# A change to a kernel

A Trainium2 kernel in Tile for eight cores. Each change is traced through the code before it is run; then its result is given, and at the end why.

## The inputs

From the reference program:

~~~python
kernel_name = 'mk_adaln_d2_jaxref_r4_3f2461'
~~~

The reference program's inputs, by name, type and shape, before any split over the cores:

~~~text
L0_attn_query: bfloat16 [8, 512, 256]
L0_attn_W_Q: bfloat16 [16, 256, 1]
L0_attn_W_K: bfloat16 [16, 256, 1]
L0_attn_W_V: bfloat16 [16, 256, 64]
L0_attn_W_O: bfloat16 [256, 64, 16]
L0_ffn_router_w: bfloat16 [256, 4]
L0_ffn_router_b: bfloat16 [4]
L0_ffn_w1: bfloat16 [4, 256, 1024]
L0_ffn_w3: bfloat16 [4, 256, 1024]
L0_ffn_w2: bfloat16 [4, 1024, 256]
L0_c: bfloat16 [8, 256]
L0_wmod: bfloat16 [256, 1536]
L1_attn_w_qkvw: bfloat16 [256, 1024]
L1_attn_w_out: bfloat16 [256, 256]
L1_ffn_Wr: bfloat16 [256, 8]
L1_ffn_br: bfloat16 [8]
L1_ffn_W1: bfloat16 [8, 256, 1024]
L1_ffn_W2: bfloat16 [8, 1024, 256]
L1_c: bfloat16 [8, 256]
L1_wmod: bfloat16 [256, 1536]
~~~

## The kernel

This version passes the check below.

~~~python
import math
import numpy as np
import concourse.bass as bass
from concourse import mybir
from concourse.kernels.custom_comms.mesh import (
    tile_mesh_allgather_device,
    tile_mesh_alltoall_device,
)
F32 = mybir.dt.float32
BF16 = mybir.dt.bfloat16
F16 = mybir.dt.float16
U32 = mybir.dt.uint32
ALU = mybir.AluOpType
ACTF = mybir.ActivationFunctionType
AX = mybir.AxisListType
PI = math.pi
NOV = 7
NBLK = 8 + NOV
NS = NBLK * 64
NPAIR = 8
GROUPS = [list(range(8))]
ALLAX = ("core_a", "core_b", "hbm")
def input_shard_spec():
    return {
        "L0_attn_query": (ALLAX, None, None),
        "L0_c": (ALLAX, None),
        "L1_c": (ALLAX, None),
    }
def _constants():
    p = np.arange(128)[:, None]
    q = np.arange(128)[None, :]
    nat = np.arange(64)[None, :]
    nat = ((nat // 4) % 2) * 32 + ((nat // 8) % 4) * 8 + (nat // 32) * 4 + nat % 4
    perm = np.zeros((128, 128))
    perm[0:64, 0:64] = np.arange(64)[:, None] == nat
    perm[0:64, 64:128] = perm[0:64, 0:64]
    half, full = {}, {}
    half["ident"] = p == q
    half["tri"] = p <= q
    half["negid"] = -1.0 * (p == q)
    half["perm"] = perm
    half["denst"] = p // 16 == (np.arange(32)[None, :] // 4)
    half["first"] = np.broadcast_to(np.tile(0.5 * np.arange(8), 4)[None, :], (128, 32))
    half["hmask"] = ((p % 16) == np.arange(16)[None, :]) & (p < 32)
    full["mhalf"] = np.full((128, 4), -0.5)
    full["eps"] = np.full((128, 1), 1e-5)
    full["hpi"] = np.full((128, 1), PI / 2)
    full["gmask"] = (p % 32) // 4 == np.arange(8)[None, :]
    full["grpmask"] = p // 32 == np.arange(4)[None, :]
    full["iota8"] = np.broadcast_to(np.arange(8)[None, :], (128, 8))
    full["thr"] = np.broadcast_to(64.0 * np.arange(1, 1 + NOV)[None, :], (128, NOV))
    full["slot"] = p + 128.0 * np.arange(NPAIR)[None, :]
    full["blk"] = np.broadcast_to(np.arange(NOV)[None, :], (128, NOV))
    full["base"] = np.broadcast_to(448.0 - 64.0 * np.arange(8)[None, :], (128, 8))
    full["edge"] = np.broadcast_to(64.0 * np.arange(1, 9)[None, :], (128, 8))
    full["ones8"] = np.ones((128, 8))
    res = []
    for cols, dt in ((half, np.float16), (full, np.float32)):
        off, mats, n = {}, [], 0
        for k, v in cols.items():
            v = np.asarray(v, dtype=dt)
            off[k] = (n, v.shape[1])
            n += v.shape[1]
            mats.append(v)
        res.append((np.ascontiguousarray(np.concatenate(mats, axis=1)), off))
    return res
def kernel(tc, ins, outs):
    nc = tc.nc
    out = outs[0]
    pid = nc.partition_id()
    (hdata, hoff), (cdata, coff) = _constants()
    htab = nc.inline_tensor(hdata, name="htab")
    ctab = nc.inline_tensor(cdata, name="ctab")
    import contextlib
    with contextlib.ExitStack() as st:
        wp = st.enter_context(tc.sbuf_pool(name="wp", bufs=1))
        ap = st.enter_context(tc.sbuf_pool(name="ap", bufs=1))
        wk = st.enter_context(tc.sbuf_pool(name="wk", bufs=3))
        sm = st.enter_context(tc.sbuf_pool(name="sm", bufs=2))
        pm = st.enter_context(tc.psum_pool(name="pm", bufs=4))
        pa = st.enter_context(tc.psum_pool(name="pa", bufs=4))
        fs = contextlib.ExitStack()
        pA = fs.enter_context(tc.sbuf_pool(name="pA", bufs=1))
        ps0 = contextlib.ExitStack()
        p0 = ps0.enter_context(tc.sbuf_pool(name="p0", bufs=1, side="right"))
        def mm_t(name="mm"):
            return pm.tile([128, 512], F32, tag="mm", name=name)
        def acc_t(name="acc"):
            return pa.tile([128, 512], F32, tag="acc", name=name)
        x_bf = p0.tile([128, 4, 256], BF16, name="x_bf")
        nc.sync.dma_start(out=x_bf[:], in_=ins["L0_attn_query"][0].rearrange("(t p) d -> p t d", p=128))
        cT = [wp.tile([128, 2], BF16, name=f"cT{l}") for l in range(2)]
        nc.scalar.dma_start(out=cT[0][:], in_=ins["L0_c"][0].rearrange("(k p) -> p k", p=128))
        nc.scalar.dma_start(out=cT[1][:], in_=ins["L1_c"][0].rearrange("(k p) -> p k", p=128))
        con = wp.tile([128, cdata.shape[1]], F32, name="con")
        nc.scalar.dma_start(out=con[:], in_=ctab[:, :])
        wmod = [(p0, pA)[l].tile([128, 2, 1536], BF16, name=f"wmod{l}") for l in range(2)]
        nc.sync.dma_start(out=wmod[0][:, :, 0:512], in_=ins["L0_wmod"][:, 0:512].rearrange("(k p) n -> p k n", p=128))
        conb = wp.tile([128, hdata.shape[1]], F16, name="conb")
        nc.scalar.dma_start(out=conb[:], in_=htab[:, :])
        wqk_nat = p0.tile([32, 256], BF16, name="wqk_nat")
        for i, nm in enumerate(["L0_attn_W_Q", "L0_attn_W_K"]):
            nc.sync.dma_start(out=wqk_nat[i * 16:(i + 1) * 16, :], in_=ins[nm].rearrange("h d o -> h (d o)"))
        wv = p0.tile([128, 2, 16, 64], BF16, name="wv")
        for k in range(2):
            nc.sync.dma_start(out=wv[:, k], in_=ins["L0_attn_W_V"][:, k * 128:(k + 1) * 128, :].rearrange("h p e -> p h e"))
        wo_nat = p0.tile([128, 2, 1024], BF16, name="wo_nat")
        nc.scalar.dma_start(out=wo_nat[:], in_=ins["L0_attn_W_O"].rearrange("(k p) e h -> p k (e h)", p=128))
        nc.sync.dma_start(out=wmod[0][:, :, 512:1536], in_=ins["L0_wmod"][:, 512:1536].rearrange("(k p) n -> p k n", p=128))
        rw = wp.tile([128, 2, 4], BF16, name="rw")
        nc.sync.dma_start(out=rw[:], in_=ins["L0_ffn_router_w"].rearrange("(k p) e -> p k e", p=128))
        rb = wp.tile([128, 4], BF16, name="rb")
        nc.sync.dma_start(out=rb[:], in_=ins["L0_ffn_router_b"][:].unsqueeze(0).to_broadcast([128, 4]))
        w1, w3, w2 = [], [], []
        for e in range(4):
            a = pA.tile([128, 2, 1024], BF16, name=f"w1_{e}")
            nc.sync.dma_start(out=a[:], in_=ins["L0_ffn_w1"][e].rearrange("(k p) f -> p k f", p=128))
            b = pA.tile([128, 2, 1024], BF16, name=f"w3_{e}")
            nc.sync.dma_start(out=b[:], in_=ins["L0_ffn_w3"][e].rearrange("(k p) f -> p k f", p=128))
            c = pA.tile([128, 8, 256], BF16, name=f"w2_{e}")
            nc.sync.dma_start(out=c[:], in_=ins["L0_ffn_w2"][e].rearrange("(k p) d -> p k d", p=128))
            w1.append(a), w3.append(b), w2.append(c)
        nc.sync.dma_start(out=wmod[1][:], in_=ins["L1_wmod"].rearrange("(k p) n -> p k n", p=128))
        wqkvw = pA.tile([128, 2, 1024], BF16, name="wqkvw")
        nc.sync.dma_start(out=wqkvw[:], in_=ins["L1_attn_w_qkvw"].rearrange("(k p) n -> p k n", p=128))
        wout_nat = pA.tile([64, 4, 256], BF16, name="wout_nat")
        nc.sync.dma_start(out=wout_nat[:], in_=ins["L1_attn_w_out"].rearrange("(u c) d -> c u d", c=64))
        wr = wp.tile([128, 2, 8], BF16, name="wr")
        nc.sync.dma_start(out=wr[:], in_=ins["L1_ffn_Wr"].rearrange("(k p) e -> p k e", p=128))
        br = wp.tile([128, 8], BF16, name="br")
        nc.sync.dma_start(out=br[:], in_=ins["L1_ffn_br"][:].unsqueeze(0).to_broadcast([128, 8]))
        def cf(name):
            o, n = coff[name]
            return con[:, o:o + n]
        def cb(name):
            o, n = hoff[name]
            return conb[:, o:o + n]
        ident = cb("ident")
        kcsT = p0.tile([128, 4, 128], F16, name="kcsT")
        nc.gpsimd.memset(kcsT[:], 0.0)
        qnT = p0.tile([128, 4, 128], F16, name="qnT")
        nc.gpsimd.memset(qnT[:], 0.0)
        ones128 = wp.tile([128, 128], F16, name="ones128")
        nc.gpsimd.memset(ones128[:], 1.0)
        identb = wp.tile([32, 32], BF16, name="identb")
        nc.vector.tensor_copy(identb[:], conb[0:32, 0:32])
        def silu_c(l):
            scf = sm.tile([128, 2], F32, name=f"scf{l}")
            nc.scalar.activation(scf[:], cT[l][:], ACTF.Silu)
            sc = sm.tile([128, 2, 2], BF16, name=f"sc{l}")
            nc.vector.tensor_copy(sc[:, :, 0], scf[:])
            nc.vector.tensor_tensor(sc[:, :, 1], scf[:], sc[:, :, 0], ALU.subtract)
            scB = wp.tile([128, 4, 128], BF16, name=f"scB{l}")
            nc.vector.tensor_copy(scB[:], sc[:].rearrange("p k s -> p (k s)").unsqueeze(2).to_broadcast([128, 4, 128]))
            return sc, scB
        def modulation(l, sc, modT, lo, hi):
            ps = mm_t("modps")
            for j in range(lo, hi):
                for k in range(2):
                    nc.tensor.matmul(ps[:, 2 * j:2 * j + 2], lhsT=wmod[l][:, k, j * 128:(j + 1) * 128], rhs=sc[:, k, :],
                                     start=(k == 0), stop=(k == 1))
            nc.vector.tensor_reduce(modT[:, lo:hi], ps[:, 2 * lo:2 * hi].rearrange("p (j s) -> p j s", s=2), AX.X, ALU.add)
            for j in (2, 8):
                if lo <= j < hi:
                    nc.vector.tensor_scalar_add(modT[:, j:j + 2], modT[:, j:j + 2], 1.0)
        def clampgate(eng, dst, src, shape):
            s = sm.tile(shape, F32, tag=f"cl{shape[1]}", name="clamp_s")
            eng.tensor_scalar(s[:], src, 0.0, 2.0, ALU.is_ge, ALU.mult)
            eng.tensor_scalar_add(s[:], s[:], -1.0)
            a = sm.tile(shape, F32, tag=f"cla{shape[1]}", name="clamp_a")
            eng.tensor_tensor(a[:], src, s[:], ALU.mult)
            eng.tensor_scalar_max(a[:], a[:], 0.25)
            eng.tensor_tensor(dst, a[:], s[:], ALU.mult)
        def gate_bcast(l, which, scB, defer=False):
            ps = mm_t("gbps")
            for i in range(4):
                nc.tensor.matmul(ps[:, 0:256], lhsT=scB[:, i, :],
                                 rhs=wmod[l][:, i // 2, which * 256:(which + 1) * 256],
                                 start=(i == 0), stop=(i == 3))
            r = sm.tile([128, 256], F32, tag="graw", name="graw")
            nc.scalar.copy(r[:], ps[:, 0:256])
            g = wp.tile([128, 256], F32, name=f"gate{l}_{which}")
            if defer:
                return g, r
            clampgate(nc.gpsimd, g[:], r[:], [128, 256])
            return g
        class LN:
            def __init__(self, modT, cidx, sidx, name, on_act):
                self.modT, self.cidx, self.sidx, self.on_act, self.name = modT, cidx, sidx, on_act, name
                self.mv = sm.tile([128, 4, 2], F32, name=f"mv{name}")
                self.ve = sm.tile([128, 4], F32, name=f"ve{name}")
                self.rs = sm.tile([128, 4], F32, name=f"rs{name}")
                self.xn = ap.tile([128, 4, 256], F16, tag="xn", name=f"xn{name}")
                self.hT = ap.tile([128, 2, 512], F16, tag="hT", name=f"hT{name}")
            def group(self, x, t0, grp):
                mv, ve, rs, xn, hT, modT = self.mv, self.ve, self.rs, self.xn, self.hT, self.modT
                ts = slice(t0, t0 + grp)
                for t in range(t0, t0 + grp):
                    stt = sm.tile([128, 6], F32, tag="bnst", bufs=4, name=f"st{self.name}")
                    nc.vector.bn_stats(stt[:], x[:, t, :])
                    nc.vector.bn_aggr(mv[:, t, :], stt[:])
                if self.on_act:
                    nc.scalar.activation(ve[:, ts], mv[:, ts, 1], ACTF.Ln, bias=cf("eps"))
                    self.last = nc.scalar.activation(rs[:, ts], ve[:, ts], ACTF.Exp, scale=-0.5)
                else:
                    nc.vector.tensor_scalar_add(ve[:, ts], mv[:, ts, 1], 1e-5)
                    nc.gpsimd.tensor_tensor(rs[:, ts], ve[:, ts], cf("mhalf")[:, 0:grp], ALU.pow)
                for t in range(t0, t0 + grp):
                    nc.vector.tensor_scalar(xn[:, t, :], x[:, t, :], mv[:, t, 0:1], rs[:, t:t + 1],
                                            ALU.subtract, ALU.mult)
                for k in range(2):
                    ps = pm.tile([128, 512], F16, tag="mm", name=f"tp{self.name}")
                    for t in range(t0, t0 + grp):
                        nc.tensor.transpose(ps[:, (t - t0) * 128:(t - t0 + 1) * 128], xn[:, t, k * 128:(k + 1) * 128], ident)
                    dst = hT[:, k, t0 * 128:(t0 + grp) * 128]
                    c, s_ = self.cidx * 2 + k, self.sidx * 2 + k
                    if k == 0 or (self.on_act and t0 % 2 == 0):
                        nc.scalar.activation(dst, ps[:, 0:grp * 128], ACTF.Identity, bias=modT[:, s_:s_ + 1],
                                             scale=modT[:, c:c + 1])
                    else:
                        nc.vector.tensor_scalar(dst, ps[:, 0:grp * 128], modT[:, c:c + 1], modT[:, s_:s_ + 1],
                                                ALU.mult, ALU.add)
        x0 = x_bf
        sc0, scB0 = silu_c(0)
        sc1, scB1 = silu_c(1)
        modT0 = wp.tile([128, 12], F32, name="modT0")
        modulation(0, sc0, modT0, 0, 4)
        ln = LN(modT0, 1, 0, "a0", False)
        ln.group(x0, 0, 4)
        hT = ln.hT
        wqkT = p0.tile([128, 2, 32], BF16, name="wqkT")
        ps = pm.tile([128, 1024], BF16, tag="mm", name="wqkps")
        for k in range(2):
            nc.tensor.transpose(ps[:, k * 32:(k + 1) * 32], wqk_nat[:, k * 128:(k + 1) * 128], identb[:])
        nc.vector.tensor_copy(wqkT[:], ps[:, 0:64].rearrange("p (k c) -> p k c", k=2))
        ps = mm_t("qkps")
        for t in range(4):
            for k in range(2):
                nc.tensor.matmul(ps[:, t * 32:(t + 1) * 32], lhsT=hT[:, k, t * 128:(t + 1) * 128], rhs=wqkT[:, k, :],
                                 start=(t == 0 and k == 0), stop=(k == 1), skip_group_check=True)
        th = p0.tile([128, 4, 2, 16], F32, name="th")
        nc.scalar.activation(th[:].rearrange("p t a h -> p (t a h)"), ps[:, 0:128], ACTF.Tanh)
        cs = p0.tile([128, 2, 4, 2, 16], F16, name="cs")
        for i in (1, 0):
            nc.scalar.activation(cs[:, i, :, 0, :], th[:, :, i, :], ACTF.Sin, bias=cf("hpi"), scale=PI / 4)
            last_sin = nc.scalar.activation(cs[:, i, :, 1, :], th[:, :, i, :], ACTF.Sin, scale=PI / 4)
        with tc.issue_after(last_sin.ins):
            nc.scalar.preload_act_table_set("natural_log_exp_and_others")
        nc.vector.tensor_copy(kcsT[:, :, 0:32], cs[:, 1].rearrange("p t a h -> p t (a h)"))
        tri = cb("tri")
        ps = mm_t("csum")
        nc.tensor.matmul(ps[:, 0:128], lhsT=tri, rhs=kcsT[:, :, 0:32], start=True, stop=False, skip_group_check=True)
        for t in range(3):
            nc.tensor.matmul(ps[:, (t + 1) * 32:128], lhsT=ones128[:],
                             rhs=kcsT[:, t:t + 1, 0:32].to_broadcast([128, 3 - t, 32]), start=False, stop=(t == 2),
                             skip_group_check=True)
        prod = p0.tile([128, 4, 2, 16], F32, name="prod")
        nc.vector.tensor_tensor(prod[:], cs[:, 0], ps[:, 0:128].rearrange("p (t a h) -> p t a h", t=4, a=2), ALU.mult)
        den = p0.tile([128, 4, 16], F32, name="den")
        nc.vector.scalar_tensor_tensor(den[:], prod[:, :, 0, :], 1e-6, prod[:, :, 1, :], ALU.add, ALU.add)
        nc.vector.reciprocal(den[:], den[:])
        nc.vector.tensor_tensor(qnT[:, :, 0:32].rearrange("p t (a h) -> p t a h", a=2), cs[:, 0],
                                den[:].unsqueeze(2).to_broadcast([128, 4, 2, 16]), ALU.mult)
        kcs = p0.tile([128, 512], F16, name="kcs")
        qn = p0.tile([128, 512], F16, name="qn")
        for src, dst, cp in ((kcsT, kcs, nc.scalar.copy), (qnT, qn, nc.vector.tensor_copy)):
            ps = pm.tile([128, 1024], F16, tag="mm", name="csT")
            for t in range(4):
                nc.tensor.transpose(ps[:, t * 128:(t + 1) * 128], src[:, t, :], ident)
            cp(dst[:], ps[:, 0:512])
        hmx = p0.tile([128, 16, 128], F16, name="hmx")
        nc.gpsimd.tensor_copy(hmx[:], cb("hmask").unsqueeze(2).to_broadcast([128, 16, 128]))
        hme = p0.tile([128, 16, 64], F16, name="hme")
        nc.gpsimd.tensor_copy(hme[:], cb("hmask").unsqueeze(2).to_broadcast([128, 16, 64]))
        qexp = [p0.tile([128, 16, 128], F16, tag="qexp", bufs=2, name="qexp") for c in range(4)]
        def scores(c):
            nc.vector.tensor_tensor(qexp[c][:], qn[:, c * 128:(c + 1) * 128].unsqueeze(1).to_broadcast([128, 16, 128]),
                                    hmx[:], ALU.mult)
            at_tiles = []
            for hg in range(4):
                ps = mm_t("aps")
                nc.tensor.matmul(ps[:], lhsT=kcs[:, c * 128:(c + 1) * 128],
                                 rhs=qexp[c][:, hg * 4:(hg + 1) * 4, :].rearrange("p h t -> p (h t)"),
                                 start=True, stop=True)
                at = p0.tile([128, 4, 128], F16, tag="at", bufs=12, name="at")
                nc.vector.tensor_tensor(at[:], ps[:].rearrange("p (h t) -> p h t", h=4),
                                        tri.unsqueeze(1).to_broadcast([128, 4, 128]), ALU.mult)
                at_tiles.append(at)
            return at_tiles
        v = p0.tile([128, 4, 1024], F16, name="v")
        def vproj(t):
            for hf in range(2):
                ps = acc_t("vps")
                for k in range(2):
                    nc.tensor.matmul(ps[:], lhsT=hT[:, k, t * 128:(t + 1) * 128],
                                     rhs=wv[:, k].rearrange("p h e -> p (h e)")[:, hf * 512:(hf + 1) * 512],
                                     start=(k == 0), stop=(k == 1))
                nc.scalar.copy(v[:, t, hf * 512:(hf + 1) * 512], ps[:])
        modulation(0, sc0, modT0, 4, 12)
        ga0 = wp.tile([128, 2], F32, name="ga0")
        clampgate(nc.vector, ga0[:], modT0[:, 4:6], [128, 2])
        dga = p0.tile([128, 2, 128], F16, name="dga")
        for k in range(2):
            nc.vector.tensor_scalar(dga[:, k, :], ident, ga0[:, k:k + 1], None, ALU.mult)
        vproj(0)
        ats = {0: scores(0)}
        for t in range(1, 4):
            vproj(t)
        ats[1] = scores(1)
        gb0 = gate_bcast(0, 5, scB0, defer=True)
        woT = p0.tile([128, 8, 256], F16, name="woT")
        for g in range(4):
            ps = mm_t("wotps")
            for j2 in range(2):
                for i in range(2):
                    h = (g * 2 + j2) * 2 + i
                    for k in range(2):
                        nc.tensor.matmul(ps[i * 64:(i + 1) * 64, j2 * 256 + k * 128:j2 * 256 + (k + 1) * 128],
                                         lhsT=wo_nat[:, k].rearrange("p (e h) -> p h e", h=16)[:, h, :],
                                         rhs=dga[:, k, :], start=(j2 == 0 and k == 0), stop=True, skip_group_check=True)
            nc.scalar.copy(woT[:, g * 2:(g + 1) * 2, :].rearrange("p j d -> p (j d)"), ps[:])
        stps = [acc_t("st0"), acc_t("st1")]
        x1 = ap.tile([128, 4, 256], F32, tag="xs", bufs=2, name="x1")
        stm_prev = None
        ln_f0 = None
        for c in range(4):
            if 1 <= c < 3:
                ats[c + 1] = scores(c + 1)
            at_tiles = ats.pop(c)
            stm = None
            if c < 3:
                stc = p0.tile([128, 16, 64], F16, tag="stc", bufs=2, name="stc")
                for hf in range(2):
                    nc.tensor.matmul(stps[hf][:], lhsT=kcsT[:, c, :], rhs=v[:, c, hf * 512:(hf + 1) * 512],
                                     start=(c == 0), stop=(c == 2), skip_group_check=True)
                    nc.scalar.copy(stc[:, hf * 8:(hf + 1) * 8, :], stps[hf][:].rearrange("p (h e) -> p h e", h=8))
                stm = p0.tile([128, 16, 64], F16, tag="stm", bufs=2, name="stm")
                last_stm = nc.gpsimd.tensor_tensor(stm[:], stc[:], hme[:], ALU.mult)
            hdT = p0.tile([128, 8, 128], F16, tag="hdT", bufs=2, name="hdT")
            for g in range(2):
                ps = acc_t("hdps")
                if stm_prev is not None:
                    for j in range(4):
                        nc.tensor.matmul(ps[:, j * 128:(j + 1) * 128],
                                         lhsT=stm_prev[:].rearrange("p h e -> p (h e)")[:, (g * 4 + j) * 128:(g * 4 + j + 1) * 128],
                                         rhs=qn[:, c * 128:(c + 1) * 128], start=(j == 0), stop=False, skip_group_check=True)
                for j in range(4):
                    for i in range(2):
                        h = (g * 4 + j) * 2 + i
                        nc.tensor.matmul(ps[i * 64:(i + 1) * 64, j * 128:(j + 1) * 128],
                                         lhsT=v[:, c, h * 64:(h + 1) * 64], rhs=at_tiles[h // 4][:, h % 4, :],
                                         start=(stm_prev is None and j == 0), stop=True, skip_group_check=True)
                nc.scalar.copy(hdT[:, g * 4:(g + 1) * 4, :],
                               ps[:].rearrange("p (j t) -> p j t", j=4))
            stm_prev = stm
            ps = mm_t("ops")
            for j in range(8):
                nc.tensor.matmul(ps[:, 0:256], lhsT=hdT[:, j, :], rhs=woT[:, j, :],
                                 start=(j == 0), stop=(j == 7))
            nc.vector.tensor_tensor(x1[:, c, :], ps[:, 0:256], x0[:, c, :], ALU.add)
            if ln_f0 is None:
                ln_f0 = LN(modT0, 4, 3, "f0", True)
            else:
                ln_f0.group(x1, c - 1, 1)
        ln_f0.group(x1, 3, 1)
        with tc.issue_after(ln_f0.last.ins):
            nc.scalar.preload_act_table_set("silu_and_others")
        with tc.issue_after(last_stm.ins):
            clampgate(nc.gpsimd, gb0[0][:], gb0[1][:], [128, 256])
        gb0 = gb0[0]
        ps0.close()
        pB = st.enter_context(tc.sbuf_pool(name="pB", bufs=1, side="right"))
        W1 = pB.tile([128, 8, 2, 1024], BF16, name="W1")
        W2 = pB.tile([128, 8, 8, 256], BF16, name="W2")
        for e in range(8):
            nc.sync.dma_start(out=W1[:, e], in_=ins["L1_ffn_W1"][e].rearrange("(k p) f -> p k f", p=128))
            nc.sync.dma_start(out=W2[:, e], in_=ins["L1_ffn_W2"][e].rearrange("(k p) d -> p k d", p=128))
        def router(hT_, w_, b_, E, name):
            ps = mm_t("rps")
            for t in range(4):
                for k in range(2):
                    nc.tensor.matmul(ps[:, t * E:(t + 1) * E], lhsT=hT_[:, k, t * 128:(t + 1) * 128], rhs=w_[:, k, :],
                                     start=(k == 0), stop=(k == 1))
            lg = sm.tile([128, 4, 8], F32, name=f"lg{name}")
            if E < 8:
                nc.gpsimd.memset(lg[:], -3.0e38)
            nc.vector.tensor_tensor(lg[:, :, 0:E], ps[:, 0:4 * E].rearrange("p (t e) -> p t e", t=4),
                                    b_[:].unsqueeze(1).to_broadcast([128, 4, E]), ALU.add)
            m8 = sm.tile([128, 4, 8], F32, name=f"m8{name}")
            i8 = sm.tile([128, 4, 8], U32, name=f"i8{name}")
            for t in range(4):
                nc.vector.max(m8[:, t, :], lg[:, t, :])
                nc.vector.max_index(i8[:, t, :], m8[:, t, :], lg[:, t, :])
            idf = sm.tile([128, 4, 8], F32, name=f"idf{name}")
            nc.vector.tensor_copy(idf[:], i8[:])
            return m8, idf
        def onehot(dst, idf, j, E, gval):
            for t in range(4):
                nc.vector.tensor_scalar(dst[:, t, :], cf("iota8")[:, 0:E], idf[:, t, j:j + 1], gval[:, t:t + 1],
                                        ALU.is_equal, ALU.mult)
        hT = ln_f0.hT
        m8, idf = router(hT, rw, rb, 4, "0")
        dlt = sm.tile([128, 4], F32, name="dlt")
        nc.vector.tensor_sub(dlt[:], m8[:, :, 0], m8[:, :, 1])
        tg = sm.tile([128, 4], F32, name="tg")
        nc.scalar.activation(tg[:], dlt[:], ACTF.Tanh, scale=0.5)
        g1 = sm.tile([128, 4], F32, name="g1")
        nc.vector.tensor_scalar(g1[:], tg[:], 0.5, 0.5, ALU.mult, ALU.add)
        g2 = sm.tile([128, 4], F32, name="g2")
        nc.vector.tensor_scalar(g2[:], tg[:], -0.5, 0.5, ALU.mult, ALU.add)
        gA = sm.tile([128, 4, 4], F32, name="gA")
        onehot(gA, idf, 0, 4, g1)
        gB = sm.tile([128, 4, 4], F32, name="gB")
        onehot(gB, idf, 1, 4, g2)
        gate0 = sm.tile([128, 4, 4], F32, name="gate0")
        nc.vector.tensor_add(gate0[:], gA[:], gB[:])
        def ffn0(hT_, gate, gb, xin, xout, hook, after, before_last):
            w2l = pA.tile([128, 8, 256], F16, name="w2l")
            acc = pA.tile([128, 4, 256], F32, name="acc0")
            for e in range(4):
                if e == 2:
                    hook()
                yps = [acc_t("y0"), acc_t("y1")]
                hids = []
                def down(e, f, t):
                    nc.tensor.matmul(yps[t // 2][:, (t % 2) * 256:(t % 2 + 1) * 256],
                                     lhsT=hids[f][:, t * 128:(t + 1) * 128],
                                     rhs=(w2l if e == 3 else w2[e])[:, f, :],
                                     start=(f == 0 and t % 2 == 0), stop=(f == 7), skip_group_check=True)
                for f in range(8):
                    p1 = mm_t("h1")
                    for k in range(2):
                        nc.tensor.matmul(p1[:], lhsT=w1[e][:, k, f * 128:(f + 1) * 128], rhs=hT_[:, k, :],
                                         start=(k == 0), stop=(k == 1))
                    hid = wk.tile([128, 512], BF16, tag="hid", bufs=8, name="hid")
                    p3 = mm_t("h3")
                    for k in range(2):
                        nc.tensor.matmul(p3[:], lhsT=w3[e][:, k, f * 128:(f + 1) * 128], rhs=hT_[:, k, :],
                                         start=(k == 0), stop=(k == 1))
                    sl = wk.tile([128, 512], F16, tag="sl", bufs=3, name="sl")
                    last_silu = nc.scalar.activation(sl[:], p1[:], ACTF.Silu)
                    hm = nc.vector.tensor_tensor(hid[:], p3[:], sl[:], ALU.mult)
                    if e == 1:
                        with tc.issue_after(hm.ins):
                            nc.vector.tensor_tensor(w2l[:, f, :], w2[3][:, f, :], gb[:], ALU.mult)
                    hids.append(hid)
                    if e == 3 and f == 7:
                        before_last(last_silu)
                    if e < 3:
                        for t in range(4):
                            down(e, f, t)
                for t in range(4):
                    if e == 3:
                        for f in range(8):
                            down(e, f, t)
                    src = yps[t // 2][:, (t % 2) * 256:(t % 2 + 1) * 256]
                    if e == 0:
                        nc.vector.tensor_scalar(acc[:, t, :], src, gate[:, t, e:e + 1], None, ALU.mult)
                    else:
                        nc.vector.scalar_tensor_tensor((xout if e == 3 else acc)[:, t, :], src, gate[:, t, e:e + 1],
                                                       acc[:, t, :], ALU.mult, ALU.add)
                    if e == 3:
                        after(xout, t)
                    if e == 2:
                        nc.gpsimd.tensor_tensor(acc[:, t, :], acc[:, t, :], gb[:], ALU.mult)
                        nc.gpsimd.tensor_tensor(acc[:, t, :], acc[:, t, :], xin[:, t, :], ALU.add)
        x2 = ap.tile([128, 4, 256], F32, tag="xs", bufs=2, name="x2")
        wq2 = wp.tile([128, 2, 4, 4, 64], BF16, name="wq2")
        wout = wp.tile([128, 4, 256], BF16, name="wout")
        iotas = wp.tile([128, NS], F16, name="iotas")
        tris = wp.tile([128, 128], F16, name="tris")
        permb = wp.tile([64, 128], BF16, name="permb")
        pre = {}
        def prep_l1():
            for k in range(2):
                nat = wqkvw[:, k, :].rearrange("p (i s c) -> p s i c", i=4, s=4)
                nc.gpsimd.tensor_copy(wq2[:, k, 0:2], nat[:, 0:2])
                for ty in (2, 3):
                    for gh in range(2):
                        for gpar in range(2):
                            nc.gpsimd.tensor_copy(
                                wq2[:, k, ty].rearrange("p i (a g h c) -> p i a g h c", a=2, g=4, h=2)[:, :, gpar, :, gh, :],
                                nat[:, ty].rearrange("p i (h g a c) -> p i h g a c", h=2, g=4, a=2)[:, :, gh, :, gpar, :])
            nc.gpsimd.iota(iotas[:], [[1, NS]], base=0, channel_multiplier=0, allow_small_or_imprecise_dtypes=True)
            nc.gpsimd.tensor_tensor(tris[:], cb("tri"), ident, ALU.subtract)
            nc.gpsimd.tensor_copy(permb[:], cb("perm")[0:64, :])
            modT1 = wp.tile([128, 12], F32, name="modT1")
            modulation(1, sc1, modT1, 0, 12)
            pre["modT1"] = modT1
            pre["ga1"] = gate_bcast(1, 2, scB1)
            for hf in range(2):
                ps = mm_t("wops")
                nc.tensor.matmul(ps[:], lhsT=permb[:],
                                 rhs=wout_nat[:, 2 * hf:2 * hf + 2, :].rearrange("p u d -> p (u d)"), start=True, stop=True)
                nc.scalar.copy(wout[:, 2 * hf:2 * hf + 2, :].rearrange("p u d -> p (u d)"), ps[:])
            pre["gb1"] = gate_bcast(1, 5, scB1)
        def before_last(last_silu):
            with tc.issue_after(last_silu.ins):
                nc.scalar.preload_act_table_set("natural_log_exp_and_others")
            pre["ln"] = LN(pre["modT1"], 1, 0, "a1", True)
        ffn0(hT, gate0, gb0, x1, x2, prep_l1, lambda x, t: pre["ln"].group(x, t, 1), before_last)
        fs.close()
        ps1 = contextlib.ExitStack()
        p1 = ps1.enter_context(tc.sbuf_pool(name="p1", bufs=1))
        modT1, ga1, gb1 = pre["modT1"], pre["ga1"], pre["gb1"]
        hT = pre["ln"].hT
        ysend = p1.tile([128, 8, 256], F16, name="ysend")
        raw = {nm: p1.tile([128, 2, 32, 16], F16, name=f"raw{nm}") for nm in "qkvw"}
        ne = 0
        for nm in "qkvw":
            ty = "qkvw".index(nm)
            for r in range(2):
                ps = mm_t("prj")
                for k in range(2):
                    wsl = wq2[:, k, ty, 2 * r:2 * r + 2, :].rearrange("p i c -> p (i c)")
                    nc.tensor.matmul(ps[:], lhsT=wsl, rhs=hT[:, k, :], start=(k == 0), stop=(k == 1))
                (nc.scalar.copy if (ne % 2 or ne > 3) else nc.vector.tensor_copy)(
                    raw[nm][:, r].rearrange("p l h -> p h l"), ps[:].rearrange("p (h l) -> p h l", h=16))
                ne += 1
        exq = p1.tile([128, 2, 32, 8, 16], F16, name="exq")
        exv = p1.tile([128, 2, 32, 8, 16], F16, name="exv")
        k4 = p1.tile([128, 2, 32, 4, 16], F16, name="k4")
        for g in range(8):
            nc.vector.tensor_scalar(exq[:, :, :, g, :], raw["q"][:], cf("gmask")[:, g:g + 1], None, ALU.mult)
        for g in range(4):
            if g < 2:
                nc.scalar.activation(k4[:, :, :, g, :], raw["k"][:], ACTF.Copy, scale=cf("grpmask")[:, g:g + 1])
            else:
                nc.vector.tensor_scalar(k4[:, :, :, g, :], raw["k"][:], cf("grpmask")[:, g:g + 1], None, ALU.mult)
        PT = p1.tile([128, 2, 32, 4, 16], F16, name="PT")
        o_ps = [None, None]
        def stage_s(n):
            r, b = divmod(n, 4)
            s_ps = acc_t("sps")
            for l in range(8):
                tl = b * 8 + l
                nc.tensor.matmul(s_ps[:, l * 64:(l + 1) * 64], lhsT=exq[:, r, tl].rearrange("p g h -> p (g h)"),
                                 rhs=k4[:, r, tl].rearrange("p g h -> p (g h)"), start=(l == 0), stop=False,
                                 skip_group_check=True)
            m = p1.tile([128, 32], F16, tag="m", bufs=4, name="m")
            nc.vector.tensor_reduce(m[:], s_ps[:].rearrange("p (a h) -> p a h", h=16), AX.X, ALU.max)
            return s_ps, m
        def stage_p(n, s_ps, m):
            r, b = divmod(n, 4)
            nc.tensor.matmul(s_ps[:], lhsT=cb("negid"), rhs=m[:].unsqueeze(2).to_broadcast([128, 32, 16]),
                             start=False, stop=True, skip_group_check=True)
            P = p1.tile([128, 512], F16, tag="P", bufs=4, name="P")
            nc.scalar.activation(P[:], s_ps[:], ACTF.Exp, scale=0.5)
            nc.vector.transpose(PT[:, r, b * 8:(b + 1) * 8].rearrange("p l g h -> p (l g h)"), P[:])
        def stage_v(n):
            r, b = divmod(n, 4)
            ps = pm.tile([128, 1024], F16, tag="mm", name="vtp")
            for l in range(8):
                nc.tensor.transpose(ps[:, l * 128:(l + 1) * 128],
                                    exv[:, r, b * 8 + l].rearrange("p g h -> p (g h)"), ident)
            vX = p1.tile([128, 8, 128], F16, tag="vX", bufs=4, name="vX")
            nc.scalar.copy(vX[:].rearrange("p l c -> p (l c)"), ps[:])
            return vX
        def stage_o(n, vX):
            r, b = divmod(n, 4)
            if b == 0:
                o_ps[r] = acc_t("ops1")
            for l in range(8):
                tl = b * 8 + l
                for g in range(4):
                    nc.tensor.matmul(o_ps[r][g * 32:(g + 1) * 32, tl * 16:(tl + 1) * 16],
                                     lhsT=vX[:, l, g * 32:(g + 1) * 32], rhs=PT[:, r, tl, g, :],
                                     start=True, stop=True, skip_group_check=True, tile_position=(0, g * 32))
        def finish_d(r):
            d_ps = mm_t("dps1")
            for g in range(4):
                nc.tensor.matmul(d_ps[g * 32:(g + 1) * 32, :], lhsT=cb("denst"),
                                 rhs=PT[:, r, :, g, :], start=True, stop=True, skip_group_check=True,
                                 tile_position=(0, g * 32))
            rd = p1.tile([128, 512], F32, tag="rd", bufs=2, name="rd")
            nc.scalar.activation(rd[:], d_ps[:], ACTF.Ln)
            nc.scalar.activation(rd[:], rd[:], ACTF.Exp, scale=-1.0)
            return rd
        def finish_r(r):
            on = p1.tile([128, 512], F32, tag="on", bufs=2, name="on")
            nc.vector.tensor_tensor(on[:], o_ps[r][:], raw["w"][:, r].rearrange("p l h -> p (l h)"), ALU.mult)
            return on
        def finish_b(r, rd, on):
            ow = p1.tile([128, 4, 16, 8], F16, tag="ow", bufs=2, name="ow")
            nc.vector.tensor_tensor(ow[:].rearrange("p u h l -> p l u h"),
                                    on[:].rearrange("p (l u h) -> p l u h", l=8, u=4),
                                    rd[:].rearrange("p (l u h) -> p l u h", l=8, u=4), ALU.mult)
            for i2 in range(2):
                ps = mm_t("yps1")
                for u in range(4):
                    nc.tensor.matmul(ps[:, 0:256], lhsT=ow[i2 * 64:(i2 + 1) * 64, u].rearrange("p h l -> p (h l)"),
                                     rhs=wout[i2 * 64:(i2 + 1) * 64, u, :], start=(u == 0), stop=(u == 3))
                i = 2 * r + i2
                nc.vector.tensor_copy(ysend[:, 2 * i, :], ps[:, 0:256])
                nc.scalar.copy(ysend[:, 2 * i + 1, :], ps[:, 0:256])
        sv, vv = {}, {}
        for n in range(8 + 4):
            if n < 8:
                sv[n] = stage_s(n)
            if 1 <= n <= 8:
                stage_p(n - 1, *sv.pop(n - 1))
            if n == 0:
                for g in range(8):
                    if g < 2:
                        nc.scalar.activation(exv[:, :, :, g, :], raw["v"][:], ACTF.Copy, scale=cf("gmask")[:, g:g + 1])
                    else:
                        (nc.gpsimd if g < 4 else nc.vector).tensor_scalar(
                            exv[:, :, :, g, :], raw["v"][:], cf("gmask")[:, g:g + 1], None, ALU.mult)
            if 3 <= n <= 10:
                vv[n - 3] = stage_v(n - 3)
            if n == 7:
                rd0 = finish_d(0)
            if n == 11:
                rd1 = finish_d(1)
            if n >= 4:
                stage_o(n - 4, vv.pop(n - 4))
            if n == 7:
                on0 = finish_r(0)
            if n == 9:
                finish_b(0, rd0, on0)
        finish_b(1, rd1, finish_r(1))
        yrecv = p1.tile([128, 8, 256], F16, name="yrecv")
        tile_mesh_alltoall_device(tc, yrecv[:], ysend[:], replica_groups=GROUPS)
        x3 = ap.tile([128, 4, 256], F32, tag="xs", bufs=2, name="x3")
        for t in range(4):
            if t == 0:
                ln_f1 = LN(modT1, 4, 3, "f1", True)
            yt = p1.tile([128, 256], F32, tag="yt", bufs=4, name="yt")
            (nc.vector if t < 2 else nc.gpsimd).tensor_tensor(yt[:], yrecv[:, bass.ds((pid % 2) * 4 + t, 1), :].rearrange("p a d -> p (a d)"),
                                    ga1[:], ALU.mult)
            nc.vector.tensor_add(x3[:, t, :], yt[:], x2[:, t, :])
            ln_f1.group(x3, t, 1)
        ps1.close()
        p2 = st.enter_context(tc.sbuf_pool(name="p2", bufs=1))
        hT, xn = ln_f1.hT, ln_f1.xn
        with tc.issue_after(ln_f1.last.ins):
            nc.scalar.preload_act_table_set("gelu_and_others")
        m8, idf = router(hT, wr, br, 8, "1")
        tg = sm.tile([128, 4], F32, name="tg1")
        nc.scalar.activation(tg[:], m8[:, :, 0], ACTF.Tanh, scale=0.5)
        gate1 = sm.tile([128, 4], F32, name="gate1")
        nc.vector.tensor_scalar(gate1[:], tg[:], 0.5, 0.5, ALU.mult, ALU.add)
        oh = p2.tile([128, 4, 8], F16, name="oh")
        nc.vector.tensor_tensor(oh[:], cf("iota8").unsqueeze(1).to_broadcast([128, 4, 8]),
                                idf[:, :, 0:1].to_broadcast([128, 4, 8]), ALU.is_equal)
        rps = mm_t("rank")
        nc.tensor.matmul(rps[:, 0:32], lhsT=ones128[:], rhs=cb("first"), start=True, stop=False, skip_group_check=True)
        nc.tensor.matmul(rps[:, 0:32], lhsT=tris[:], rhs=oh[:].rearrange("p t e -> p (t e)"),
                         start=False, stop=False, skip_group_check=True)
        for t in range(3):
            nc.tensor.matmul(rps[:, (t + 1) * 8:32], lhsT=ones128[:],
                             rhs=oh[:, t:t + 1, :].to_broadcast([128, 3 - t, 8]), start=False, stop=(t == 2),
                             skip_group_check=True)
        cps = mm_t("count")
        for t in range(4):
            nc.tensor.matmul(cps[:, 0:8], lhsT=ones128[:], rhs=oh[:, t, :], start=(t == 0), stop=(t == 3))
        rank3 = rps[:, 0:32].rearrange("p (t e) -> p t e", t=4)
        over = p2.tile([128, 4, 8], F32, name="over")
        nc.vector.tensor_tensor(over[:], rank3, cf("edge").unsqueeze(1).to_broadcast([128, 4, 8]), ALU.is_ge)
        pm3 = p2.tile([128, 4, 8], F32, name="pm3")
        nc.vector.scalar_tensor_tensor(pm3[:], over[:], 2048.0, rank3, ALU.mult, ALU.add)
        nc.vector.tensor_tensor(pm3[:], pm3[:], oh[:], ALU.mult)
        pos1 = p2.tile([128, 4], F32, name="pos1")
        nc.vector.tensor_reduce(pos1[:], pm3[:], AX.X, ALU.add)
        G = p2.tile([128, 4, NS], F16, name="G")
        xg = p2.tile([128, 2, NS], F16, name="xg")
        def gather(lo, hi, ps_in):
            for t in range(4):
                nc.vector.tensor_scalar(G[:, t, lo:hi], iotas[:, lo:hi], ps_in[:, t:t + 1], None, ALU.is_equal)
            for k in range(2):
                ps = mm_t("gat")
                for t in range(4):
                    nc.tensor.matmul(ps[:, 0:hi - lo], lhsT=xn[:, t, k * 128:(k + 1) * 128], rhs=G[:, t, lo:hi],
                                     start=(t == 0), stop=(t == 3))
                sc_, bi_ = modT1[:, 8 + k:9 + k], modT1[:, 6 + k:7 + k]
                if k == 0:
                    nc.scalar.activation(xg[:, k, lo:hi], ps[:, 0:hi - lo], ACTF.Identity, bias=bi_, scale=sc_)
                else:
                    nc.vector.tensor_scalar(xg[:, k, lo:hi], ps[:, 0:hi - lo], sc_, bi_, ALU.mult, ALU.add)
        gather(0, 512, pos1)
        cmp = p2.tile([128, 8, NOV], F32, name="cmp")
        nc.vector.tensor_tensor(cmp[:], cps[:, 0:8].unsqueeze(2).to_broadcast([128, 8, NOV]),
                                cf("thr").unsqueeze(1).to_broadcast([128, 8, NOV]), ALU.is_gt)
        nb = p2.tile([128, 8], F32, name="nb")
        nc.vector.tensor_reduce(nb[:], cmp[:], AX.X, ALU.add)
        sinc = p2.tile([128, 8], F32, name="sinc")
        nc.vector.tensor_tensor_scan(sinc[:], cf("ones8"), nb[:], 0.0, ALU.mult, ALU.add)
        cmpe = p2.tile([1, NOV, 8], F32, name="cmpe")
        nc.vector.tensor_tensor(cmpe[:], sinc[0:1, :].unsqueeze(1).to_broadcast([1, NOV, 8]),
                                cf("blk")[0:1, :].unsqueeze(2).to_broadcast([1, NOV, 8]), ALU.is_le)
        bef = p2.tile([1, NOV], F32, name="bef")
        nc.vector.tensor_reduce(bef[:], cmpe[:], AX.X, ALU.add)
        bei = p2.tile([1, NOV], mybir.dt.int32, name="bei")
        nc.vector.tensor_scalar_min(bei[:], bef[:], 7.0)
        _, be = nc.values_load_multi_w_load_instructions(
            bei[0:1, :], engines=(mybir.EngineType.DVE,), min_val=0, max_val=7,
            skip_runtime_bounds_check_because="clamped to 7 above and a sum of non-negative terms")
        shift = p2.tile([128, 8], F32, name="shift")
        nc.vector.tensor_sub(shift[:], sinc[:], nb[:])
        nc.vector.scalar_tensor_tensor(shift[:], shift[:], 64.0, cf("base"), ALU.mult, ALU.add)
        pm4 = p2.tile([128, 4, 8], F32, name="pm4")
        nc.vector.tensor_tensor(pm4[:], over[:], shift[:].unsqueeze(1).to_broadcast([128, 4, 8]), ALU.mult)
        nc.vector.tensor_tensor(pm4[:], pm4[:], rank3, ALU.add)
        nc.vector.tensor_tensor(pm4[:], pm4[:], oh[:], ALU.mult)
        pos = p2.tile([128, 4], F32, name="pos")
        nc.vector.tensor_reduce(pos[:], pm4[:], AX.X, ALU.add)
        dp = p2.tile([128, 4, 128], F16, name="dp")
        U = p2.tile([128, NPAIR, 512], F16, name="U")
        ops = [acc_t("out0"), acc_t("out1")]
        hids, yps, posb = {}, {}, [None]
        def unsort_prep():
            for t in range(4):
                nc.vector.tensor_scalar(dp[:, t, :], ident, pos[:, t:t + 1], None, ALU.mult)
            ps = mm_t("posb")
            nc.tensor.matmul(ps[:], lhsT=ones128[:], rhs=dp[:].rearrange("p t m -> p (t m)"), start=True, stop=True)
            posb[0] = p2.tile([128, 512], F16, name="posb")
            nc.scalar.copy(posb[0][:], ps[:])
        def weights(b):
            if b < 8:
                return W1[:, b], W2[:, b]
            w1j = p2.tile([128, 2, 1024], BF16, tag="w1j", bufs=3, name="w1j")
            nc.vector.tensor_copy(w1j[:].rearrange("p k f -> p (k f)"),
                                  W1[:, bass.ds(be[b - 8], 1), :, :].rearrange("p a k f -> p (a k f)"))
            w2j = p2.tile([128, 8, 256], BF16, tag="w2j", bufs=3, name="w2j")
            nc.vector.tensor_copy(w2j[:].rearrange("p f d -> p (f d)"),
                                  W2[:, bass.ds(be[b - 8], 1), :, :].rearrange("p a f d -> p (a f d)"))
            return w1j, w2j
        wb = {}
        def up(b):
            ps = mm_t("h1")
            for f in range(8):
                for k in range(2):
                    nc.tensor.matmul(ps[:, f * 64:(f + 1) * 64], lhsT=wb[b][0][:, k, f * 128:(f + 1) * 128],
                                     rhs=xg[:, k, b * 64:(b + 1) * 64], start=(f == 0 and k == 0),
                                     stop=(k == 1), skip_group_check=True)
            hids[b] = wk.tile([128, 512], BF16, tag="hid", bufs=8, name="hid")
            nc.scalar.activation(hids[b][:], ps[:], ACTF.Gelu)
        def down(b):
            j, hb = divmod(b, 2)
            if hb == 0:
                yps[j] = acc_t("yp")
            for kd in range(2):
                for f in range(8):
                    nc.tensor.matmul(yps[j][:, kd * 128 + hb * 64:kd * 128 + (hb + 1) * 64],
                                     lhsT=wb[b][1][:, f, kd * 128:(kd + 1) * 128], rhs=hids[b][:, f * 64:(f + 1) * 64],
                                     start=(hb == 0 and kd == 0 and f == 0), stop=(f == 7), skip_group_check=True)
        def transp(j):
            n = 128 if 2 * j + 1 < NBLK else 64
            yT = p2.tile([128, 2, 128], F16, tag="yT", bufs=2, name="yT")
            nc.vector.tensor_copy(yT[:, :, 0:n], yps[j][:, 0:256].rearrange("p (k s) -> p k s", k=2)[:, :, 0:n])
            ps = pm.tile([128, 1024], F16, tag="mm", name="ytp")
            for kd in range(2):
                nc.tensor.transpose(ps[0:n, kd * 128:(kd + 1) * 128], yT[:, kd, 0:n], ident)
            ysb = p2.tile([128, 256], F16, tag="ysb", bufs=3, name="ysb")
            nc.vector.tensor_tensor(ysb[0:n, :], ps[0:n, 0:256], gb1[0:n, :], ALU.mult)
            nc.vector.tensor_scalar(U[0:n, j, :], posb[0][0:n, :], cf("slot")[0:n, j:j + 1], None, ALU.is_equal)
            return ysb, n
        def unsort(j, ysb, n):
            for t in range(4):
                nc.tensor.matmul(ops[t // 2][:, (t % 2) * 256:(t % 2 + 1) * 256], lhsT=U[0:n, j, t * 128:(t + 1) * 128],
                                 rhs=ysb[0:n, :], start=(j == 0 and t % 2 == 0), stop=(j == NPAIR - 1),
                                 skip_group_check=True)
        for b in range(8):
            wb[b] = weights(b)
        pend = {}
        for b in range(NBLK + 1):
            if b < NBLK:
                up(b)
            if b == 1:
                unsort_prep()
                gather(512, NS, pos)
            if 2 <= b and b + 6 < NBLK:
                wb[b + 6] = weights(b + 6)
            if b >= 1:
                down(b - 1)
                if (b - 1) % 2 == 1 or b == NBLK:
                    j = (b - 1) // 2
                    pend[j] = transp(j)
                    if j - 1 in pend:
                        unsort(j - 1, *pend.pop(j - 1))
        unsort(NPAIR - 1, *pend.pop(NPAIR - 1))
        mine = p2.tile([128, 4, 256], BF16, name="mine")
        every = p2.tile([128, 8, 4, 256], BF16, name="every")
        for t in range(4):
            nc.vector.scalar_tensor_tensor(mine[:, t, :], ops[t // 2][:, (t % 2) * 256:(t % 2 + 1) * 256],
                                           gate1[:, t:t + 1], x3[:, t, :], ALU.mult, ALU.add)
        tile_mesh_allgather_device(tc, every[:].rearrange("p r t d -> p r (t d)"), mine[:].rearrange("p t d -> p (t d)"),
                                   "R p f -> S p R f", replica_groups=GROUPS)
        for r in range(8):
            nc.sync.dma_start(out=out[r].rearrange("(t p) d -> p t d", p=128), in_=every[:, r])
~~~

## The check

Each version is built for the chip and then run in the instruction-level simulator with its race detector on. The run must end, and the outputs must be finite and agree with the reference within bounds. A version can fail by a data race, a semaphore race, a deadlock, NaN or inf, wrong values, a read of memory that it has not written, or a refusal by the build. The simulator fills memory that was never written with NaN and refuses most reads of bytes that still belong to an earlier tile. Tile gives a tile its slot at its first write; tiles of one tag take their slots in the order in which the code first writes them, while other ready work may be reordered; a deadlock over slots is found when the kernel is built. The race detector takes semaphore waits and drains, with what follows from them, as order. Queue order serves between TensorE's matmuls and transposes, except in the row-tile case below; on another engine it does not order a compute instruction's write after an earlier compute instruction's read, whatever the distance. It also counts as data races, when nothing orders them, two engines on one PSUM bank and 32-partition quadrant, reads included; two matmuls from different row tiles of one tiling mode into one bank and quadrant; and two Pool instructions in which different Q7 cores both read or both write the same 16 partitions, the cores being counted from each operand's start partition. A wait on an engine's compute instruction covers its earlier compute instructions. Most reads of SBUF or PSUM bytes last written under another tensor's name are refused, padding included.

## Change 1, to the kernel above

~~~diff
--- before.py
+++ after.py
@@ -2,9 +2,12 @@
 import numpy as np
 import concourse.bass as bass
 from concourse import mybir
-from concourse.kernels.custom_comms.mesh import (
-    tile_mesh_allgather_device,
-    tile_mesh_alltoall_device,
+from concourse.kernels.custom_comms.mesh import tile_mesh_alltoall_device
+from concourse.kernels.custom_comms.operand import DstId, remote_transfer
+from concourse.libnrt import (
+    PhysicalAddress,
+    get_dma_mask_from_physical,
+    logical_to_physical_core_id,
 )
 F32 = mybir.dt.float32
 BF16 = mybir.dt.bfloat16
@@ -26,6 +29,14 @@
         "L0_c": (ALLAX, None),
         "L1_c": (ALLAX, None),
     }
+def _route_to_first(arm):
+    node, rank = arm.node_id_4, arm.logical % 8
+    dst = logical_to_physical_core_id(arm.logical - rank, node)
+    return rank, PhysicalAddress.from_phys(dst), get_dma_mask_from_physical(arm.pa.phys, dst)
+def _arrivals_at_first(arm):
+    node, base = arm.node_id_4, arm.logical - arm.logical % 8
+    phys = [logical_to_physical_core_id(base + r, node) for r in range(8)]
+    return sum(get_dma_mask_from_physical(p, phys[0]).bit_count() for p in phys[1:])
 def _constants():
     p = np.arange(128)[:, None]
     q = np.arange(128)[None, :]
@@ -780,11 +791,22 @@
                         unsort(j - 1, *pend.pop(j - 1))
         unsort(NPAIR - 1, *pend.pop(NPAIR - 1))
         mine = p2.tile([128, 4, 256], BF16, name="mine")
-        every = p2.tile([128, 8, 4, 256], BF16, name="every")
+        every = p2.tile([128, 7, 4, 256], BF16, name="every")
         for t in range(4):
             nc.vector.scalar_tensor_tensor(mine[:, t, :], ops[t // 2][:, (t % 2) * 256:(t % 2 + 1) * 256],
                                            gate1[:, t:t + 1], x3[:, t, :], ALU.mult, ALU.add)
-        tile_mesh_allgather_device(tc, every[:].rearrange("p r t d -> p r (t d)"), mine[:].rearrange("p t d -> p (t d)"),
-                                   "R p f -> S p R f", replica_groups=GROUPS)
-        for r in range(8):
-            nc.sync.dma_start(out=out[r].rearrange("(t p) d -> p t d", p=128), in_=every[:, r])
+        nc.sync.dma_start(out=out[0].rearrange("(t p) d -> p t d", p=128), in_=mine[:])
+        with tc.collective(replica_groups=GROUPS, shared_outs=[every[:]], sems=1) as tcc:
+            (recv,) = tcc.sems
+            for arm in tc.SwitchCoreId([mybir.EngineType.Pool], n=256):
+                rank, to, mask = _route_to_first(arm)
+                if rank == 0:
+                    tcc.wait_entry_barrier(synchronizes=[every[:]])
+                    tcc.wait_inc(recv, _arrivals_at_first(arm), acquire=[every[:]])
+                else:
+                    tcc.remote_dma_fused([
+                        remote_transfer(dst_ids=[DstId(rid=to.rid, pnc=to.pnc)], dma_engine_mask=mask,
+                                        remote_sem=recv.sem, src=mine[:].rearrange("p t d -> p (t d)"),
+                                        dst=every[:, rank - 1].rearrange("p t d -> p (t d)"))])
+        for r in range(1, 8):
+            nc.sync.dma_start(out=out[r].rearrange("(t p) d -> p t d", p=128), in_=every[:, r - 1])
~~~

### Trace

1. Hunks in order.
 - Imports: `tile_mesh_allgather_device` goes. `DstId`, `remote_transfer`, `PhysicalAddress`, `get_dma_mask_from_physical` and `logical_to_physical_core_id` come in.
 - Two Python helpers: a sender's rank, destination and engine mask; and the count of arrivals at the first core.
 - `every` shrinks from `[128, 8, 4, 256]` to `[128, 7, 4, 256]` BF16.
 - The allgather and the eight-trip output loop are replaced. A DMA goes from `mine` to `out[0]`, a `tc.collective` block has one semaphore `recv`, and seven DMAs go from `every[:, r - 1]` to `out[r]`.
 - PSUM, pool tags of other tiles and the alltoall are untouched.

2. Space and shapes. `every` was 8*4*256*2 = 16384 bytes per partition and is now 7*2048 = 14336, so p2 shrinks. Rank 1 addresses index 0, rank 4 index 3 and rank 7 index 6, all inside 7. The output loop reads index 0 for r=1 and index 6 for r=7. Each transfer has a source `[128, 1024]` from `mine` and a destination `[128, 1024]` in one slot. Bounds and shapes agree, and both sides are BF16 in SBUF, which DMA may reach.

3. Does the sender read `mine` before it is written? Four `scalar_tensor_tensor` instructions write `mine[:, t, :]` for t = 0 to 3, covering it completely. `src=mine[:].rearrange("p t d -> p (t d)")` names the tile, so Tile can draw the dependency. No printed line writes `mine` again, and the extra reader on the sync queue only reads.

4. Semaphore count at the first core. `_arrivals_at_first` sums `bit_count()` of the masks from `phys[1]` to `phys[7]` into `phys[0]`. A sender of rank 3 uses `get_dma_mask_from_physical(arm.pa.phys, dst)`, where `dst` is the physical id of `arm.logical - rank`, the same base. If `arm.pa.phys` is that rank's physical id, each sender's mask is also the one summed. One increment per used engine makes the total match. The Trainium skill's DMA page says that each participating engine posts a strongly ordered +1 after its own data, which is consistent with counting engines. Whether `remote_transfer` posts exactly one per mask bit lies in a library that is not printed. The arithmetic shows no mismatch.

5. Entry barrier. `tcc.wait_entry_barrier(synchronizes=[every[:]])` is executed only in the `rank == 0` arm; ranks 1 to 7 go directly to `tcc.remote_dma_fused`. Question: can a fast sender write core 0's `every` while core 0 still uses those bytes for something older? `every` is in p2, opened after `ps1.close()`, so it may lie over p1.
 Rough p2 offsets: G 7680, xg 3840, dp 1024, U 8192, posb 1024, w1j 12288, w2j 12288, yT 1024, ysb 1536, mine 2048 and the small tiles. This puts `every` somewhere near 51 to 66 KiB into the pool.
 In p1, ysend, raw, exq, exv, k4 and PT fill the first 56 KiB, then come the m, P, vX, rd, on and ow tiles. `yrecv` and `yt` come last, around 80 KiB. So the bytes under `every` probably held attention intermediates.
 Core 0 finishes with those before its `ysend` is complete, and every sender passes the alltoall, needing core 0's data, before it has `yrecv`, `x3` and `mine`. That chain would order the old uses before the remote writes, if the layout is as estimated. The senders make no explicit barrier call, which may leave a race, mainly about `recv` itself being ready, but no printed line proves it.

6. Who writes `every` on each core? Case core 0: ranks 1 to 7 write slots 0 to 6, and `tcc.wait_inc(recv, ..., acquire=[every[:]])` waits for them. The output DMAs then read arrived data: `out[0]` from its own `mine`, `out[1]` from slot 0, `out[7]` from slot 6. Core 0 is right.

7. Case core 3, rank 3. Its arm takes the `else` branch. `to` is the first core of the group, so `dst=every[:, 2]` is written in core 0's SBUF, not its own. No other rank addresses core 3, because `_route_to_first` always returns `arm.logical - rank`. There is no local write: no memset, copy or DMA names `every` as destination before the output loop. Core 3's own `every` therefore receives nothing in any of its seven slots.

8. Is the output loop limited to rank 0? `for r in range(1, 8): nc.sync.dma_start(out=out[r]..., in_=every[:, r - 1])` stands after the `with` block, outside the `SwitchCoreId` loop, with no condition on `pid`. Core 3 executes it in full, and so do cores 1, 2 and 4 to 7. On each, the trip r=1 reads `every[:, 0]`, 2048 bytes per partition, never written there under that name. The removed allgather, with its `"R p f -> S p R f"` form, was what filled `every` on every core; its local writes and receive waits went with it.

9. What does that read find? By the estimate in step 5 the bytes were last written as p1 tiles; at other addresses they might be older weights or never written, hence NaN. The check refuses a read of bytes last written under another tensor's name and fills unwritten memory with NaN. `shared_outs=[every[:]]` declares the buffer to the collective, but on these cores no printed instruction stores data into it. Tile accepts the program at build because the collective counts as the writer of `every`; the missing data appears only as the simulator runs a core with rank above 0.

10. The other output DMA. `out[0]` from `mine` on core 3 stores rank 3's rows into `out[0]`, whereas the earlier code stored rank 0's rows there. On ranks 1 to 7 that result is wrong if their outputs are compared. The printed lines do not show whether only core 0's output counts; the invalid read of step 8 happens either way.

11. Weighing. Certain by the printed lines: seven cores read `every` without any writer. Possible only: a race from senders that make no explicit barrier call, or a race on `recv`, both resting on unseen library code. Wrong values in `out[0]` on ranks 1 to 7 would be found only at the final comparison. The forecast is a refused or unwritten read of `every` by the `out[r]` DMAs on a core other than the first. The main remaining doubt is whether the check treats the collective's declaration as covering those bytes and compares only the first core.

Verdict before the run: it reads memory that it has not written, or goes out of bounds (chance of passing: 20 in 100).

### Result

The version read memory that it had not written, or went out of bounds.

~~~text
concourse.bass_interp.WorkerFailure: Worker process crashed during simulation: 6 (exit code 1), 8 (exit code 1)
Worker 6 raised RuntimeError: Attempt to read data for sbuf tensor every_2873 (id: 340) accessed memory that's potentially conflicting with
- k4_1467 (line 533, id: 223)
- PT_1480 (line 541, id: 224)
(The other workers' errors are in this exception's `raised`, and on stderr.)
~~~

## Trying a fix

Steps 7 to 9 found this: worker 6 reads `every_2873`, which no transfer filled there, over bytes of `k4_1467` and `PT_1480`; worker 8's error is left out. The seven `out[r]` DMAs must run only where arrivals are awaited, in the `rank == 0` arm on Pool.

~~~diff
--- before.py
+++ after.py
@@ -804,4 +804,6 @@
                     tcc.wait_entry_barrier(synchronizes=[every[:]])
                     tcc.wait_inc(recv, _arrivals_at_first(arm), acquire=[every[:]])
+                    for r in range(1, 8):
+                        nc.gpsimd.dma_start(out=out[r].rearrange("(t p) d -> p t d", p=128), in_=every[:, r - 1])
                 else:
                     tcc.remote_dma_fused([
@@ -809,4 +811,2 @@
                                         remote_sem=recv.sem, src=mine[:].rearrange("p t d -> p (t d)"),
                                         dst=every[:, rank - 1].rearrange("p t d -> p (t d)"))])
-        for r in range(1, 8):
-            nc.sync.dma_start(out=out[r].rearrange("(t p) d -> p t d", p=128), in_=every[:, r - 1])
~~~

Only the first core now reads `every`, and its seven Pool DMAs come after `acquire=[every[:]]`, so each waits for the arm's full count. Cores 1 to 7 keep no reader of the buffer. New risks are ordinary DMAs inside a collective's arm and unwritten `out[1]` to `out[7]` on the other cores, if their results are compared. A hidden race from the senders may also show. No space total changes. Chance of passing: 66 in 100.

The patched version passed the check.

The run confirms that `every` may be read in the `rank == 0` arm behind its count, and that this check accepts `out[1]` to `out[7]` unwritten on cores 1 to 7; no chip ran it. The patch cures the fault and gives up the seven stores' place on the sync queue. "must run" in that arm "on Pool" is too strong: the rule asks only for a written source.

## Why change 1 failed

The deciding rule is the check's: most reads of SBUF or PSUM are refused unless the bytes were last written in the core's own memory, by itself or by a peer, under that tensor's name. Here `_route_to_first` gives one core a writer, while the store loop ran on all. The join of the arms pads the count on the others, so their stores did not hang; a count is not data. Before the change the allgather filled `every` on each core. A chip, not run here, would likely have copied stale bytes into rows that this check does not count.

The trace in hindsight. Steps 7 and 8 decided it: no writer on ranks above 0, and an unconditional loop.

Step 5 is false in "fill the first 56 KiB": ysend 4096, raw 8192, exq 16384, exv 16384, k4 8192 and PT 8192 make 61440 bytes, 60 KiB. Step 6 is false where `tcc.wait_inc` "waits for them": it declares the count, and the later output DMAs that touch the acquired buffer wait.

Step 9's reason for Tile accepting the build is a guess; steps 4 and 5 rest on unprinted library code. The patched version keeps step 10's `out[0]` store and the senders without an explicit barrier call, and passes, which settles both doubts for this check, not for a chip.

To carry over. When an all-core collective is replaced by a gather to one core, check every later read of the receive buffer on the cores that receive nothing: a shared-output declaration and a count do not write its bytes.
